# A change to a kernel

A Trainium2 kernel in raw Bass. Each change is traced through the code before it is run; then its result is given, and at the end why.

## The inputs

From the reference program:

~~~python
kernel_name = 'mk_adj_resnorm_d2_adj_r2_2b12ed'
_drawn_inputs = setup_inputs
def setup_inputs(seed: int=0):
    np.random.seed(seed)
    _w = jnp.asarray
    def _rec_inputs():
        import jax
        import jax.numpy as jnp
        _gk = jax.random.key(seed)
        x = -0.000929 + 1 * jax.random.normal(jax.random.fold_in(_gk, 1), (2048, 128), jnp.float32)
        _w = (1.0 + jnp.arange(2048, dtype=jnp.float32)) ** (-0.5)
        _w = _w / _w.mean()
        _pij = jnp.clip(0.000976562 * _w[:, None] * _w[None, :], 0.0, 1.0)
        _a = jax.random.uniform(jax.random.fold_in(_gk, 2), (2048, 2048)) < _pij
        _a = jnp.logical_or(_a, jnp.eye(2048, dtype=bool))
        _af = _a.astype(jnp.float32)
        _af = _af * jax.random.uniform(jax.random.fold_in(_gk, 3), (2048, 2048), jnp.float32, 0.05, 1)
        adj = _af
        return (x, adj)
    x, adj = _rec_inputs()
    def _L0_gnn_setup():
        import jax, jax.numpy as jnp
        import numpy as np
        N = 4096
        D = 128
        key = jax.random.key(seed)
        kx, ka, kw1, kw2 = jax.random.split(key, 4)
        x = jax.random.normal(kx, (N, D), dtype=jnp.float32)
        A = jax.random.uniform(ka, (N, N), dtype=jnp.float32)
        s = 0.05
        W1 = jax.random.normal(kw1, (D, D), dtype=jnp.float32) * s
        b1 = jnp.zeros((D,), dtype=jnp.float32)
        W2 = jax.random.normal(kw2, (D, D), dtype=jnp.float32) * s
        b2 = jnp.zeros((D,), dtype=jnp.float32)
        return {'x': x, 'A': A, 'W1': W1, 'b1': b1, 'W2': W2, 'b2': b2}
    _L0_gnn_all = _L0_gnn_setup()
    _L0_gnn_in = {k: v for k, v in _L0_gnn_all.items() if k in ('W1', 'b1', 'W2', 'b2')}
    del _L0_gnn_all
    def _L1_gnn_setup():
        import jax, jax.numpy as jnp
        import numpy as np
        N = 4096
        F_IN = 128
        FILTERS = 128
        EDGE_PROB = 0.004
        key = jax.random.key(seed)
        k_x, k_a, k_w1, k_w2, k_w3 = jax.random.split(key, 5)
        x = jax.random.normal(k_x, (N, F_IN), dtype=jnp.float32)
        A = (jax.random.uniform(k_a, (N, N)) < EDGE_PROB).astype(jnp.float32)
        scale = 1.0 / np.sqrt(F_IN)
        W1 = jax.random.normal(k_w1, (F_IN, FILTERS), dtype=jnp.float32) * scale
        W2 = jax.random.normal(k_w2, (F_IN, FILTERS), dtype=jnp.float32) * scale
        W3 = jax.random.normal(k_w3, (F_IN, FILTERS), dtype=jnp.float32) * scale
        return {'x': x, 'A': A, 'W1': W1, 'W2': W2, 'W3': W3}
    _L1_gnn_all = _L1_gnn_setup()
    _L1_gnn_in = {k: v for k, v in _L1_gnn_all.items() if k in ('W1', 'W2', 'W3')}
    del _L1_gnn_all
    return {'x': x, 'adj': adj, 'L0_gnn_W1': _L0_gnn_in['W1'], 'L0_gnn_b1': _L0_gnn_in['b1'], 'L0_gnn_W2': _L0_gnn_in['W2'], 'L0_gnn_b2': _L0_gnn_in['b2'], 'L1_gnn_W1': _L1_gnn_in['W1'], 'L1_gnn_W2': _L1_gnn_in['W2'], 'L1_gnn_W3': _L1_gnn_in['W3']}
def setup_inputs(seed=0):
    import zlib
    import numpy as np
    out = dict(_drawn_inputs(seed))
    spreads = {'L0_gnn_b1': (0.0, 0.1), 'L0_gnn_b2': (0.0, 0.1)}
    factors = {}
    for name, (base, spread) in spreads.items():
        noise = np.random.default_rng([zlib.crc32(name.encode()), seed]).standard_normal(out[name].shape)
        drawn = base * np.exp(spread * noise) if base else spread * noise
        out[name] = jnp.asarray(drawn.astype(out[name].dtype))
    for name, factor in factors.items():
        out[name] = (out[name] * factor).astype(out[name].dtype)
    return out
~~~

## The kernel

This version passes the check below. Lines that stand in the diff are not repeated here, as marked.

~~~python
from contextlib import ExitStack
import concourse.bass as bass
from concourse import mybir
P = 128
N = 2048
D = 128
TILES = N // P
CHUNK = 512
CHUNKS = N // CHUNK
TPC = CHUNK // P
# ... lines 11 to 63 stand in the diff
            at = place[0]
            size = 4
            for n in shape[1:]:
                size *= n
            place[0] += (size + 31) // 32 * 32
            return nc.alloc_sbuf_tensor_at(name, shape, dt, offset=at)
        def psum(name, shape, dt=F32):
            return ctx.enter_context(nc.psum_tensor(name, shape, dt))
# ... lines 72 to 77 stand in the diff
        ring_high = sb("ring_high", [P, RING, CHUNK], F32R)
        ring_low = sb("ring_low", [P, RING, CHUNK], F32R)
        operand_high = sb("operand_high", [P, 2, TILES, D], F32R)
        operand_low = sb("operand_low", [P, 2, TILES, D], F32R)
# ... lines 82 to 122 stand in the diff
        last_hop_groups = [slice(c * TPC, (c + 1) * TPC) for c in range(CHUNKS - 1)]
# ... lines 124 to 163 stand in the diff
        def _(pool):
            nc.gpsimd.memset(ident[:], 0.0).then_inc(ident_zero, 1)
            pool.wait_ge(ident_zero, 1)
            nc.gpsimd.affine_select(out=ident[:], in_=ident[:], compare_op=ALU.not_equal, fill=1.0, base=0,
# ... lines 168 to 282 stand in the diff
            def evacuate(hop, c):
# ... lines 284 to 451 stand in the diff
    from concourse.bass_utils import run_bass_kernel_spmd
# ... lines 453 to 462 stand in the diff
    ins = [nc.dram_tensor(name, a.shape, F32, kind="ExternalInput").ap() for name, a in arrays.items()]
    out_rows = nc.dram_tensor("out_rows", (P, TILES, D), F32, kind="ExternalOutput").ap()
    graph_layers(nc, *ins, out_rows)
    r = run_bass_kernel_spmd(nc, [arrays], core_ids=[0])
    return np.asarray(r.results[0]["out_rows"]).transpose(1, 0, 2).reshape(N, D)
~~~

## The check

Each version is built for the chip and then run in the instruction-level simulator with its race detector on. The run must end, and the outputs must be finite and agree with the reference within bounds. A version can fail by a data race, a semaphore race, a deadlock, NaN or inf, wrong values, a read of memory that it has not written, or a refusal by the build. The simulator fills memory that was never written with NaN and refuses most reads of bytes that still belong to an earlier tile. The race detector takes semaphore waits and drains, with what follows from them, as order. Queue order serves between TensorE's matmuls and transposes, except in the row-tile case below; on another engine it does not order a compute instruction's write after an earlier compute instruction's read, whatever the distance. It also counts as data races, when nothing orders them, two engines on one PSUM bank and 32-partition quadrant, reads included; two matmuls from different row tiles of one tiling mode into one bank and quadrant; and two Pool instructions in which different Q7 cores both read or both write the same 16 partitions, the cores being counted from each operand's start partition. A wait on an engine's compute instruction covers its earlier compute instructions. Most reads of SBUF or PSUM bytes last written under another tensor's name are refused, padding included.

## Change 1, to the kernel above

~~~diff
--- before.py
+++ after.py
@@ -11,53 +11,59 @@
 GROUPS = 4
 STREAMED = TILES // GROUPS - 1
 BLOCKS = GROUPS * STREAMED
-STEPS = CHUNKS * TILES
-STREAMS = CHUNKS * BLOCKS
 RING = 4
 HOPS = 5
 NORMED = (1, 4)
-WEIGHTED = (0, 2, 3, 4)
-TURNED = (1, 2, 3)
-NORM_STEPS = 4
 HALVES = 2
 EPS = 1e-5
+WIDE = TILES
+X_GROUPS = ((0, 1), (1, 4), (4, 8), (8, 12), (12, 16))
+WARM = 9
 F32 = mybir.dt.float32
 F32R = mybir.dt.float32r
 ALU = mybir.AluOpType
 ACT = mybir.ActivationFunctionType
-W1, W2, B1, B2 = 0, D, 2 * D, 2 * D + 1
-V1 = B2 + 1
-V2, V3, PARAMS = V1 + D, V1 + 2 * D, V1 + 3 * D
-def hop_order(hop):
-    if hop == 0:
-        return [(c, k) for c in range(CHUNKS) for k in range(TILES)]
+W2, B1, B2 = 0, D, D + 1
+V3 = B2 + 1
+PARAMS = V3 + D
+def tile_order(hop):
+    if hop != 2:
+        return [(hop, c, k) for c in range(CHUNKS) for k in range(TILES)]
     early = TILES - TPC
-    order = [(c, k) for c in (0, 1) for k in range(early)]
-    order += [(c, k) for c in (0, 1) for k in range(early, TILES)]
-    return order + [(c, k) for c in (2, 3) for k in range(TILES)]
-ORDER = [hop_order(hop) for hop in range(HOPS)]
-POST_AFTER = (4, 8, 4, 4)
-LIFT_AFTER, SECOND_AFTER = 3, 7
+    order = [(hop, c, k) for c in (0, 1) for k in range(early)]
+    order += [(hop, c, k) for c in (0, 1) for k in range(early, TILES)]
+    return order + [(hop, c, k) for c in (2, 3) for k in range(TILES)]
+def wide_after(hop, c):
+    return {(2, 0): 9, (2, 1): 11}.get((hop, c), 7)
+def all_steps():
+    order = [step for hop in range(HOPS) for step in tile_order(hop)]
+    after = {order.index((hop, c, TILES - 1)) + wide_after(hop, c): (hop, c, WIDE)
+             for hop in (2, 3) for c in range(CHUNKS)}
+    steps = []
+    for at, step in enumerate(order):
+        steps.append(step)
+        if at in after:
+            steps.append(after[at])
+    return steps
+STEPS = all_steps()
 def streamed(k):
     return k % (STREAMED + 1) != STREAMED
 def end_of(hop, c):
-    return hop * STEPS + ORDER[hop].index((c, TILES - 1)) + 1
+    return STEPS.index((hop, c, TILES - 1)) + 1
 def post_step(hop, c):
-    return end_of(hop, c) + (SECOND_AFTER if hop == 0 else POST_AFTER[c])
-def lift_step(c):
-    return end_of(0, c) + LIFT_AFTER
-def streams_before(step):
-    hop, at = min(step // STEPS, HOPS - 1), step
-    return hop * STREAMS + sum(streamed(k) for _, k in ORDER[hop][:at - hop * STEPS])
+    return end_of(hop, c) + (8 if (hop, c) == (2, 1) else 4)
+BEFORE = [0]
+for _, _, _k in STEPS:
+    BEFORE.append(BEFORE[-1] + streamed(_k))
+ITEMS = BEFORE[-1]
+OVERHANG = 8
 def chunk_ends(n):
     return [(hop, c) for hop in range(HOPS) for c in range(CHUNKS)
-            if (hop, c) != (HOPS - 1, CHUNKS - 1) and streams_before(end_of(hop, c)) + RING == n]
-def lifts(n):
-    return [c for c in range(CHUNKS) if streams_before(lift_step(c)) + RING == n]
+            if (hop, c) != (HOPS - 1, CHUNKS - 1) and BEFORE[end_of(hop, c)] + RING == n]
 def posts(n, later):
     return [(hop, c) for hop in range(HOPS) for c in range(CHUNKS)
-            if (hop, c) != (HOPS - 1, CHUNKS - 1) and streams_before(post_step(hop, c)) + RING + later == n]
-def graph_layers(nc: bass.Bass, a_t, x_rows, params, out_rows):
+            if (hop, c) != (HOPS - 1, CHUNKS - 1) and BEFORE[post_step(hop, c)] + RING + later == n]
+def graph_layers(nc: bass.Bass, a_t, lead_in, x_rows, params, lifts, out_rows):
     with ExitStack() as ctx:
         place = [2048]
         def sb(name, shape, dt=F32):
@@ -72,6 +78,8 @@
         def sem(name):
             return ctx.enter_context(nc.semaphore(name))
         adj = sb("adj", [P, CHUNKS, BLOCKS, CHUNK])
+        lead_blocks = range(BLOCKS - 5, BLOCKS)
+        lead = nc.alloc_sbuf_tensor_at("lead", [P, 1 + TILES, D], F32, offset=place[0] - 5 * CHUNK * 4)
         resident_high = sb("resident_high", [P, CHUNKS, GROUPS, CHUNK], F32R)
         resident_raw = nc.alloc_sbuf_tensor_at("resident_raw", [P, CHUNKS, GROUPS, CHUNK], F32, offset=place[0])
         resident_low = sb("resident_low", [P, CHUNKS, GROUPS, CHUNK], F32R)
@@ -82,41 +90,52 @@
         nodes = sb("nodes", [P, TILES, D])
         chunk_t = sb("chunk_t", [P, CHUNK])
         par = sb("par", [P, PARAMS])
+        lift_high = sb("lift_high", [P, 2, D], F32R)
+        lift_raw = nc.alloc_sbuf_tensor_at("lift_raw", [P, 2, D], F32, offset=place[0])
+        lift_low = sb("lift_low", [P, 2, D], F32R)
         ident = sb("ident", [P, P])
         stats = sb("stats", [P, TPC, 6])
         moments = sb("moments", [P, TPC, 2])
         variance = sb("variance", [P, TPC])
+        neg_mean = sb("neg_mean", [P, TPC])
         exponent = sb("exponent", [P, TPC])
         rstd = sb("rstd", [P, TPC])
-        sums = psum("sums", [P, CHUNKS, CHUNK])
-        lifted = psum("lifted", [P, CHUNK])
+        shift = sb("shift", [P, TPC])
+        filters = psum("filters", [P, CHUNKS, CHUNK])
+        pair = psum("pair", [P, 2, CHUNK])
         turned = psum("turned", [P, TPC, D])
         weighted = psum("weighted", [P, TPC, D])
         adj_in = [[sem(f"adj_in{c}_{n}") for n in range(BLOCKS)] for c in range(CHUNKS)]
         resident_in = [[sem(f"resident_in{c}_{j}") for j in range(GROUPS)] for c in range(CHUNKS)]
-        x_in = [sem(f"x_in{g}") for g in range(CHUNKS)]
+        lead_sems = [sem(f"lead_in{g}") for g in range(len(X_GROUPS))]
         layer_0_in = sem("layer_0_in")
+        x_in = sem("x_in")
+        lifts_in = sem("lifts_in")
         layer_1_in = sem("layer_1_in")
         ident_zero = sem("ident_zero")
         ident_ready = sem("ident_ready")
+        first_multiplied = sem("first_multiplied")
         high_ready = sem("high_ready")
         low_ready = sem("low_ready")
         high_used = sem("high_used")
         low_used = sem("low_used")
         resident_high_ready = sem("resident_high_ready")
         resident_low_ready = sem("resident_low_ready")
+        lift_high_ready = sem("lift_high_ready")
+        lift_low_ready = sem("lift_low_ready")
         chunk_summed = sem("chunk_summed")
         chunk_evacuated = sem("chunk_evacuated")
-        chunk_lifted = sem("chunk_lifted")
-        chunk_relued = sem("chunk_relued")
         post_multiplied = sem("post_multiplied")
         operand_high_ready = sem("operand_high_ready")
         operand_low_ready = sem("operand_low_ready")
-        products_added = sem("products_added")
         residual_added = sem("residual_added")
-        norm_step = sem("norm_step")
+        stats_ready = sem("stats_ready")
+        moments_ready = sem("moments_ready")
+        variance_ready = sem("variance_ready")
         exponent_ready = sem("exponent_ready")
         rstd_ready = sem("rstd_ready")
+        shift_ready = sem("shift_ready")
+        normalised = sem("normalised")
         out_stored = sem("out_stored")
         block = ctx.enter_context(nc.Block())
         half_tiles = TPC // HALVES
@@ -124,40 +143,52 @@
         last_hop_groups += [slice(t, t + half_tiles) for t in range(TILES - TPC, TILES, half_tiles)]
         last_banks = [weighted, turned]
         whole_groups = len(NORMED) * CHUNKS - 1
-        def measured(n):
-            if isinstance(n, int) and n > whole_groups:
-                return measured(n - 1) + NORM_STEPS - 1
-            return n * NORM_STEPS + 3
-        def applied(n):
-            if n < whole_groups:
-                return n * NORM_STEPS + NORM_STEPS
-            return measured(whole_groups + HALVES - 1) + n - whole_groups + 1
-        def added(hop, c):
-            return (hop - 2) * CHUNKS + c + 1
+        def sums_of(hop, c):
+            if hop in (0, 1, 4):
+                return filters[:, c, :]
+            if hop == 2:
+                return filters[:, 3, :] if c == 2 else pair[:, c % 3, :]
+            return pair[:, (c + 1) % 2, :]
+        def operands(hop, c):
+            return len(X_GROUPS) + hop * CHUNKS + c + 1
+        def residuals(hop, c):
+            return NORMED.index(hop) * CHUNKS + c + 1
+        def x_bank(g):
+            return turned if g % 2 else weighted
         @block.sync
         def _(sp):
             def load(c, k):
                 j, i = k // (STREAMED + 1), k % (STREAMED + 1)
                 if i < STREAMED:
                     n = j * STREAMED + i
+                    if c == CHUNKS - 1 and n == lead_blocks[0]:
+                        sp.wait_ge(first_multiplied, len(X_GROUPS))
                     sp.dma_start(adj[:, c, n, :], a_t[c, :, k, :]).then_inc(adj_in[c][n], 16)
                 else:
                     sp.dma_start(resident_raw[:, c, j, :], a_t[c, :, k, :]).then_inc(resident_in[c][j], 16)
-            for k in range(TILES):
-                if k % TPC == 0:
-                    g = k // TPC
-                    part = slice(g * TPC, (g + 1) * TPC)
-                    sp.dma_start(nodes[:, part, :], x_rows[:, part, :]).then_inc(x_in[g], 16)
+            def lead_part(g):
+                first, last = X_GROUPS[g]
+                part = slice(first + (g > 0), last + 1)
+                sp.dma_start(lead[:, part, :], lead_in[:, part, :]).then_inc(lead_sems[g], 16)
+            lead_part(0)
+            for k in range(1, TILES):
+                if k == 1:
+                    lead_part(1)
+                elif k % TPC == 2 and k // TPC + 2 < len(X_GROUPS):
+                    lead_part(k // TPC + 2)
+                elif k == TILES - TPC:
+                    sp.dma_start(par[:, W2:V3], params[:, W2:V3]).then_inc(layer_0_in, 16)
                 load(0, k)
-            sp.dma_start(par[:, W1:V1], params[:, W1:V1]).then_inc(layer_0_in, 16)
             for c in range(1, CHUNKS):
                 for k in range(TILES):
                     if streamed(k):
                         sp.wait_ge(adj_in[c - 1][k // (STREAMED + 1) * STREAMED + k % (STREAMED + 1)], 16)
                     load(c, k)
-            sp.dma_start(par[:, V1:], params[:, V1:]).then_inc(layer_1_in, 16)
+            sp.dma_start(nodes[:], x_rows[:]).then_inc(x_in, 16)
+            sp.dma_start(lift_raw[:], lifts[:]).then_inc(lifts_in, 16)
+            sp.dma_start(par[:, V3:], params[:, V3:]).then_inc(layer_1_in, 16)
             for n, tiles in enumerate(last_hop_groups):
-                sp.wait_ge(norm_step, applied(CHUNKS + n))
+                sp.wait_ge(normalised, CHUNKS + n + 1)
                 sp.dma_start(out_rows[:, tiles, :], nodes[:, tiles, :]).then_inc(out_stored, 16)
             sp.wait_ge(out_stored, 16 * len(last_hop_groups))
         @block.gpsimd
@@ -168,115 +199,109 @@
                                     pattern=[[-1, P]], channel_multiplier=1).then_inc(ident_ready, 1)
             nc.gpsimd.memset(exponent[:], -0.5).then_inc(exponent_ready, 1)
             pool.wait_ge(exponent_ready, 1)
-            for n in range(whole_groups):
-                pool.wait_ge(norm_step, measured(n))
-                nc.gpsimd.tensor_tensor(rstd[:], variance[:], exponent[:], ALU.pow).then_inc(rstd_ready, 1)
-            for half in range(HALVES):
-                part = slice(half * half_tiles, (half + 1) * half_tiles)
-                pool.wait_ge(norm_step, measured(whole_groups + half))
+            def root(n, part):
+                pool.wait_ge(variance_ready, n + 1)
                 nc.gpsimd.tensor_tensor(rstd[:, part], variance[:, part], exponent[:, part], ALU.pow
                                         ).then_inc(rstd_ready, 1)
+            for n in range(whole_groups):
+                if n:
+                    pool.wait_ge(normalised, n)
+                root(n, slice(0, TPC))
+                pool.wait_ge(rstd_ready, n + 1)
+                nc.gpsimd.tensor_tensor(shift[:], neg_mean[:], rstd[:], ALU.mult).then_inc(shift_ready, 1)
+            pool.wait_ge(normalised, whole_groups)
+            for half in range(HALVES):
+                root(whole_groups + half, slice(half * half_tiles, (half + 1) * half_tiles))
         @block.tensor
         def _(pe):
-            def lift(c):
-                pe.wait_ge(chunk_evacuated, c + 1)
-                if c == 0:
-                    pe.wait_ge(layer_0_in, 16)
-                else:
-                    pe.wait_ge(chunk_relued, c)
-                nc.tensor.matmul(lifted[:], par[:, W1:W1 + D], chunk_t[:], start=True, stop=True
-                                 ).then_inc(chunk_lifted, 1)
-            def weighted_free(hop, c):
-                if hop == 0 and c > 0:
-                    pe.wait_ge(operand_low_ready, CHUNKS + c)
-                elif hop == 2 and c == 0:
-                    pe.wait_ge(operand_low_ready, 2 * CHUNKS)
-                elif hop >= 2:
-                    pe.wait_ge(products_added, added(hop, c) - 1)
-            def turned_free(hop, c):
-                if hop == 1 and c > 0:
-                    pe.wait_ge(residual_added, c)
-                elif hop == 2 and c == 0:
+            def first_products(g):
+                pe.wait_ge(lead_sems[g], 16)
+                if g >= 2:
+                    pe.wait_ge(operand_low_ready, g - 1)
+                first, last = X_GROUPS[g]
+                for t in range(first, last):
+                    done = nc.tensor.matmul(x_bank(g)[:, t - first, :], lead[:, 1 + t, :], lead[:, 0, :],
+                                            start=True, stop=True)
+                done.then_inc(first_multiplied, 1)
+            def bank_free(hop, c):
+                if hop == 0 and c == 0:
+                    pe.wait_ge(operand_low_ready, len(X_GROUPS))
+                elif hop in (0, 2, 3) and c > 0:
+                    pe.wait_ge(operand_low_ready, operands(hop, c - 1))
+                elif hop in NORMED and c > 0:
+                    pe.wait_ge(residual_added, residuals(hop, c - 1))
+                elif hop == 2:
                     pe.wait_ge(residual_added, CHUNKS)
-                elif hop >= 2:
-                    pe.wait_ge(operand_low_ready, (hop + 1) * CHUNKS + c)
             def post(hop, c):
-                if hop == 0:
-                    pe.wait_ge(chunk_relued, c + 1)
-                else:
-                    pe.wait_ge(chunk_evacuated, hop * CHUNKS + c + 1)
-                if hop == 1 and c == 0:
-                    pe.wait_ge(ident_ready, 1)
-                if hop == 2 and c == 0:
+                pe.wait_ge(chunk_evacuated, hop * CHUNKS + c + 1)
+                if (hop, c) == (3, 0):
                     pe.wait_ge(layer_1_in, 16)
-                if hop in WEIGHTED:
-                    weighted_free(hop, c)
-                if hop in TURNED:
-                    turned_free(hop, c)
+                bank_free(hop, c)
                 for t in range(TPC):
                     tile = chunk_t[:, t * P:(t + 1) * P]
-                    if hop in TURNED:
+                    if hop in (0, 3):
+                        w = V3 if hop else W2
+                        last = nc.tensor.matmul(weighted[:, t, :], tile, par[:, w:w + D], start=True, stop=True)
+                    else:
                         last = nc.tensor.transpose(turned[:, t, :], tile, ident[:])
-                    if hop in WEIGHTED:
-                        w = {0: W2, 2: V1, 3: V2, 4: V3}[hop]
-                        last = nc.tensor.matmul(weighted[:, t, :], tile, par[:, w:w + D], start=True, stop=True)
                 last.then_inc(post_multiplied, 1)
-            def low_product(hop, n, c, k):
+            def tile_products(hop, c, k, n):
                 j, i = k // (STREAMED + 1), k % (STREAMED + 1)
+                if k == WIDE:
+                    bank = filters[:, c, :]
+                    y_high, y_low = lift_high[:, hop - 2, :], lift_low[:, hop - 2, :]
+                    first, last = hop == 2, False
+                    if (hop, c) == (2, 0):
+                        pe.wait_ge(lift_low_ready, 1)
+                else:
+                    bank = sums_of(hop, c)
+                    y_high, y_low = operand_high[:, hop % 2, k, :], operand_low[:, hop % 2, k, :]
+                    first, last = k == 0 and hop != 4, k == TILES - 1
                 if i < STREAMED:
-                    a_low = ring_low[:, n % RING, :]
+                    a_high, a_low = ring_high[:, n % RING, :], ring_low[:, n % RING, :]
+                    pe.wait_ge(high_ready, n + 1)
+                else:
+                    a_high, a_low = resident_high[:, c, j, :], resident_low[:, c, j, :]
+                    if hop == 0:
+                        pe.wait_ge(resident_high_ready, c * GROUPS + j + 1)
+                nc.tensor.matmul(bank, y_low, a_high, start=first, stop=False)
+                used = nc.tensor.matmul(bank, y_high, a_high, start=False, stop=False)
+                if i < STREAMED:
+                    used.then_inc(high_used, 1)
                     pe.wait_ge(low_ready, n + 1)
-                else:
-                    a_low = resident_low[:, c, j, :]
-                    if hop == 0:
-                        pe.wait_ge(resident_low_ready, c * GROUPS + j + 1)
-                used = nc.tensor.matmul(sums[:, c, :], operand_high[:, hop % 2, k, :], a_low,
-                                        start=False, stop=(k == TILES - 1))
+                elif hop == 0:
+                    pe.wait_ge(resident_low_ready, c * GROUPS + j + 1)
+                used = nc.tensor.matmul(bank, y_high, a_low, start=False, stop=last)
                 if i < STREAMED:
                     used.then_inc(low_used, 1)
-                return used
-            def visits(step):
-                for c in range(CHUNKS):
-                    if lift_step(c) == step:
-                        lift(c)
-                for hop in range(HOPS):
-                    for c in range(CHUNKS):
-                        if post_step(hop, c) == step:
-                            post(hop, c)
+                if k == TILES - 1:
+                    used.then_inc(chunk_summed, 1)
+            pe.wait_ge(ident_zero, 1)
+            for _ in range(WARM):
+                nc.tensor.matmul(turned[:, 0, :], ident[:], ident[:], start=True, stop=True)
             n = 0
-            for hop in range(HOPS):
-                behind = None
-                for at, (c, k) in enumerate(ORDER[hop]):
-                    visits(hop * STEPS + at)
-                    if c == 0 and k % TPC == 0:
-                        pe.wait_ge(operand_low_ready, hop * CHUNKS + k // TPC + 1)
-                    j, i = k // (STREAMED + 1), k % (STREAMED + 1)
-                    y_high, y_low = operand_high[:, hop % 2, k, :], operand_low[:, hop % 2, k, :]
-                    if i < STREAMED:
-                        a_high = ring_high[:, n % RING, :]
-                        pe.wait_ge(high_ready, n + 1)
-                    else:
-                        a_high = resident_high[:, c, j, :]
-                        if hop == 0:
-                            pe.wait_ge(resident_high_ready, c * GROUPS + j + 1)
-                    nc.tensor.matmul(sums[:, c, :], y_high, a_high, start=(k == 0), stop=False)
-                    used = nc.tensor.matmul(sums[:, c, :], y_low, a_high, start=False, stop=False)
-                    if i < STREAMED:
-                        used.then_inc(high_used, 1)
-                    if behind is not None:
-                        low_product(hop, *behind)
-                    behind = (n, c, k)
-                    if k == TILES - 1:
-                        low_product(hop, *behind).then_inc(chunk_summed, 1)
-                        behind = None
-                    n += i < STREAMED
-            pe.wait_ge(products_added, added(HOPS - 1, CHUNKS - 1) - 1)
+            for at, (hop, c, k) in enumerate(STEPS):
+                for h in range(HOPS):
+                    for chunk in range(CHUNKS):
+                        if (h, chunk) != (HOPS - 1, CHUNKS - 1) and post_step(h, chunk) == at:
+                            post(h, chunk)
+                if hop == 0 and c == 0:
+                    for g, (first, _) in enumerate(X_GROUPS):
+                        if max(first - 2, 0) == k or (first == 1 and k == 0):
+                            first_products(g)
+                    for g, (first, _) in enumerate(X_GROUPS):
+                        if first == k:
+                            pe.wait_ge(operand_low_ready, g + 1)
+                elif c == 0 and k % TPC == 0 and k != WIDE:
+                    pe.wait_ge(operand_low_ready, operands(hop - 1, k // TPC))
+                tile_products(hop, c, k, n)
+                n += streamed(k)
+            pe.wait_ge(residual_added, residuals(HOPS - 1, CHUNKS - 2))
             for half in range(HALVES):
                 pe.wait_ge(chunk_evacuated, HOPS * CHUNKS + half)
                 for t in range(half_tiles):
                     k = half * half_tiles + t
-                    last = nc.tensor.matmul(last_banks[half][:, t, :], chunk_t[:, k * P:(k + 1) * P],
-                                            par[:, V3:V3 + D], start=True, stop=True)
+                    last = nc.tensor.transpose(last_banks[half][:, t, :], chunk_t[:, k * P:(k + 1) * P], ident[:])
                 last.then_inc(post_multiplied, 1)
         @block.scalar
         def _(act):
@@ -284,168 +309,185 @@
                 act.wait_ge(chunk_summed, hop * CHUNKS + c + 1)
                 if hop or c:
                     act.wait_ge(post_multiplied, hop * CHUNKS + c)
+                sums = sums_of(hop, c)
+                if hop < 2:
+                    if (hop, c) == (0, 0):
+                        act.wait_ge(layer_0_in, 16)
+                    b = B2 if hop else B1
+                    nc.scalar.activation(chunk_t[:], sums, ACT.Relu, bias=par[:, b:b + 1]).then_inc(chunk_evacuated, 1)
+                elif hop < 4:
+                    nc.scalar.activation(chunk_t[:], sums, ACT.Copy).then_inc(chunk_evacuated, 1)
+                else:
+                    nc.scalar.activation(chunk_t[:], sums, ACT.Copy, scale=1.0 / 3.0).then_inc(chunk_evacuated, 1)
+            def operand_tiles(hop, c):
+                part = slice(c * TPC, (c + 1) * TPC)
                 if hop == 1:
-                    nc.scalar.activation(chunk_t[:], sums[:, c, :], ACT.Relu, bias=par[:, B2:B2 + 1]
-                                         ).then_inc(chunk_evacuated, 1)
-                else:
-                    nc.scalar.activation(chunk_t[:], sums[:, c, :], ACT.Copy).then_inc(chunk_evacuated, 1)
-            def relu(c):
-                act.wait_ge(layer_0_in, 16)
-                act.wait_ge(chunk_lifted, c + 1)
-                nc.scalar.activation(chunk_t[:], lifted[:], ACT.Relu, bias=par[:, B1:B1 + 1]).then_inc(chunk_relued, 1)
-            def operand_tiles(hop, c):
-                if hop == 1:
-                    act.wait_ge(norm_step, (c + 1) * NORM_STEPS)
-                    source = nodes[:, c * TPC:(c + 1) * TPC, :]
+                    act.wait_ge(normalised, c + 1)
+                    source = nodes[:, part, :]
                 else:
                     act.wait_ge(post_multiplied, hop * CHUNKS + c + 1)
-                    source = weighted[:] if hop == 0 else turned[:]
-                nc.scalar.activation(operand_high[:, (hop + 1) % 2, c * TPC:(c + 1) * TPC, :], source, ACT.Copy
+                    source = turned[:] if hop == 2 else weighted[:]
+                nc.scalar.activation(operand_high[:, (hop + 1) % 2, part, :], source, ACT.Copy
                                      ).then_inc(operand_high_ready, 1)
             def x_tiles(g):
-                part = slice(g * TPC, (g + 1) * TPC)
-                act.wait_ge(x_in[g], 16)
-                nc.scalar.activation(operand_high[:, 0, part, :], nodes[:, part, :], ACT.Copy
+                first, last = X_GROUPS[g]
+                act.wait_ge(first_multiplied, g + 1)
+                nc.scalar.activation(operand_high[:, 0, first:last, :], x_bank(g)[:, 0:last - first, :], ACT.Copy
                                      ).then_inc(operand_high_ready, 1)
+            def norm_apply(hop, c):
+                act.wait_ge(shift_ready, residuals(hop, c))
+                for t in range(TPC):
+                    tile = nodes[:, c * TPC + t, :]
+                    last = nc.scalar.activation(tile, tile, ACT.Identity, bias=shift[:, t:t + 1],
+                                                scale=rstd[:, t:t + 1])
+                last.then_inc(normalised, 1)
             def visits(n):
                 for hop, c in chunk_ends(n):
                     evacuate(hop, c)
-                for c in lifts(n):
-                    relu(c)
                 for hop, c in posts(n, 0):
                     if hop in (0, 2, 3):
                         operand_tiles(hop, c)
+                for hop, c in posts(n, 5):
+                    if hop in NORMED:
+                        norm_apply(hop, c)
                 for hop, c in posts(n, 6):
                     if hop == 1:
                         operand_tiles(hop, c)
+            act.dma_start(adj[:, 0, 0, :], a_t[0, :, 0, :]).then_inc(adj_in[0][0], 16)
             n = 0
-            for hop in range(HOPS):
-                for c, k in ORDER[hop]:
-                    j, i = k // (STREAMED + 1), k % (STREAMED + 1)
-                    if hop == 0 and c == 0 and k % TPC == 0:
-                        x_tiles(k // TPC)
-                    if i < STREAMED:
-                        visits(n)
+            for hop, c, k in STEPS:
+                j, i = k // (STREAMED + 1), k % (STREAMED + 1)
+                if hop == 0 and c == 0:
+                    for g, (first, _) in enumerate(X_GROUPS):
+                        if max(first - 1, 0) == k:
+                            x_tiles(g)
+                if (hop, c, k) == (1, 2, 0):
+                    act.wait_ge(lifts_in, 16)
+                    nc.scalar.activation(lift_high[:], lift_raw[:], ACT.Copy).then_inc(lift_high_ready, 1)
+                if i < STREAMED:
+                    visits(n)
+                    if n >= RING:
+                        act.wait_ge(high_used, n - RING + 1)
+                        act.wait_ge(low_ready, n - RING + 1)
+                    if k == WIDE:
+                        act.wait_ge(chunk_summed, hop * CHUNKS + c + 1)
+                        source = sums_of(hop, c)
+                    else:
                         if hop == 0:
                             act.wait_ge(adj_in[c][j * STREAMED + i], 16)
-                        if n >= RING:
-                            act.wait_ge(high_used, n - RING + 1)
-                            act.wait_ge(low_ready, n - RING + 1)
-                        nc.scalar.activation(ring_high[:, n % RING, :], adj[:, c, j * STREAMED + i, :], ACT.Copy
-                                             ).then_inc(high_ready, 1)
-                        n += 1
-                    elif hop == 0:
-                        act.wait_ge(resident_in[c][j], 16)
-                        nc.scalar.activation(resident_high[:, c, j, :], resident_raw[:, c, j, :], ACT.Copy
-                                             ).then_inc(resident_high_ready, 1)
+                        source = adj[:, c, j * STREAMED + i, :]
+                    nc.scalar.activation(ring_high[:, n % RING, :], source, ACT.Copy).then_inc(high_ready, 1)
+                    n += 1
+                elif hop == 0:
+                    act.wait_ge(resident_in[c][j], 16)
+                    nc.scalar.activation(resident_high[:, c, j, :], resident_raw[:, c, j, :], ACT.Copy
+                                         ).then_inc(resident_high_ready, 1)
+            for n in range(ITEMS, ITEMS + OVERHANG):
+                visits(n)
             act.wait_ge(chunk_summed, HOPS * CHUNKS)
             act.wait_ge(post_multiplied, HOPS * CHUNKS - 1)
             for half in range(HALVES):
                 part = slice(half * half_tiles * P, (half + 1) * half_tiles * P)
-                nc.scalar.activation(chunk_t[:, part], sums[:, CHUNKS - 1, part], ACT.Copy).then_inc(chunk_evacuated, 1)
+                nc.scalar.activation(chunk_t[:, part], filters[:, CHUNKS - 1, part], ACT.Copy, scale=1.0 / 3.0
+                                     ).then_inc(chunk_evacuated, 1)
         @block.vector
         def _(dve):
-            def residual(c):
-                group = nodes[:, c * TPC:(c + 1) * TPC, :]
-                dve.wait_ge(post_multiplied, CHUNKS + c + 1)
-                nc.vector.tensor_tensor(group, turned[:], group, ALU.add).then_inc(residual_added, 1)
-            def add_products(hop, c):
+            def residual(hop, c):
                 group = nodes[:, c * TPC:(c + 1) * TPC, :]
                 dve.wait_ge(post_multiplied, hop * CHUNKS + c + 1)
-                if hop > 2:
-                    dve.wait_ge(products_added, added(hop - 1, c))
-                nc.vector.scalar_tensor_tensor(group, weighted[:], 1.0 / 3.0, group, ALU.mult, ALU.add
-                                               ).then_inc(products_added, 1)
+                if (hop, c) == (1, 0):
+                    dve.wait_ge(x_in, 16)
+                elif (hop, c) == (4, 0):
+                    dve.wait_ge(normalised, CHUNKS)
+                nc.vector.tensor_tensor(group, turned[:], group, ALU.add).then_inc(residual_added, 1)
             def norm_stats(tiles):
                 for t, tile in enumerate(tiles):
                     last = nc.vector.bn_stats(stats[:, t, :], nodes[:, tile, :])
-                last.then_inc(norm_step, 1)
-            def norm_moments(n, tiles, at=0):
-                dve.wait_ge(norm_step, measured(n) - 2)
-                for t in range(len(tiles)):
+                last.then_inc(stats_ready, 1)
+            def norm_moments(n, count, at=0):
+                dve.wait_ge(stats_ready, n + 1)
+                for t in range(count):
                     last = nc.vector.bn_aggr(moments[:, at + t, :], stats[:, t, :])
-                last.then_inc(norm_step, 1)
-                dve.wait_ge(norm_step, measured(n) - 1)
-                nc.vector.tensor_scalar(variance[:, at:at + len(tiles)], moments[:, at:at + len(tiles), 1], EPS, None,
-                                        ALU.add).then_inc(norm_step, 1)
-            def norm_apply(n, tiles, at=0):
-                dve.wait_ge(rstd_ready, n + 1)
-                for t, tile in enumerate(tiles):
-                    t += at
-                    last = nc.vector.tensor_scalar(nodes[:, tile, :], nodes[:, tile, :], moments[:, t, 0:1],
-                                                   rstd[:, t:t + 1], ALU.subtract, ALU.mult)
-                last.then_inc(norm_step, 1)
+                last.then_inc(moments_ready, 1)
+                dve.wait_ge(moments_ready, n + 1)
+                if n:
+                    dve.wait_ge(shift_ready, min(n, whole_groups))
+                part = slice(at, at + count)
+                nc.vector.tensor_scalar(neg_mean[:, part], moments[:, part, 0], -1.0, None, ALU.mult)
+                nc.vector.tensor_scalar(variance[:, part], moments[:, part, 1], EPS, None, ALU.add
+                                        ).then_inc(variance_ready, 1)
             def operand_tiles(hop, c):
                 part = slice(c * TPC, (c + 1) * TPC)
-                dve.wait_ge(operand_high_ready, (hop + 1) * CHUNKS + c + 1)
+                dve.wait_ge(operand_high_ready, operands(hop, c))
                 high, low = operand_high[:, (hop + 1) % 2, part, :], operand_low[:, (hop + 1) % 2, part, :]
-                source = {0: weighted[:], 1: nodes[:, part, :]}.get(hop, turned[:])
+                source = {1: nodes[:, part, :], 2: turned[:]}.get(hop, weighted[:])
                 nc.vector.tensor_tensor(low, source, high.bitcast(F32), ALU.subtract).then_inc(operand_low_ready, 1)
             def x_tiles(g):
-                part = slice(g * TPC, (g + 1) * TPC)
+                first, last = X_GROUPS[g]
                 dve.wait_ge(operand_high_ready, g + 1)
-                nc.vector.tensor_tensor(operand_low[:, 0, part, :], nodes[:, part, :],
-                                        operand_high[:, 0, part, :].bitcast(F32), ALU.subtract
+                nc.vector.tensor_tensor(operand_low[:, 0, first:last, :], x_bank(g)[:, 0:last - first, :],
+                                        operand_high[:, 0, first:last, :].bitcast(F32), ALU.subtract
                                         ).then_inc(operand_low_ready, 1)
-            def group_of(hop, c):
-                return NORMED.index(hop) * CHUNKS + c, range(c * TPC, (c + 1) * TPC)
             def visits(n):
                 for hop, c in posts(n, 0):
-                    if hop == 1:
-                        residual(c)
-                    elif hop == 4:
-                        add_products(hop, c)
-                for hop, c in posts(n, 4):
                     if hop in NORMED:
-                        norm_apply(*group_of(hop, c))
+                        residual(hop, c)
                 for hop, c in posts(n, 1):
                     if hop in (0, 2, 3):
                         operand_tiles(hop, c)
-                    elif hop == 1:
-                        dve.wait_ge(residual_added, c + 1)
-                        norm_stats(group_of(hop, c)[1])
                     else:
-                        dve.wait_ge(products_added, added(hop, c))
-                        norm_stats(group_of(hop, c)[1])
+                        dve.wait_ge(residual_added, residuals(hop, c))
+                        norm_stats(range(c * TPC, (c + 1) * TPC))
                 for hop, c in posts(n, 2):
-                    if hop in (2, 3):
-                        add_products(hop, c)
-                    elif hop in NORMED:
-                        norm_moments(*group_of(hop, c))
+                    if hop in NORMED:
+                        norm_moments(residuals(hop, c) - 1, TPC)
                 for hop, c in posts(n, 7):
                     if hop == 1:
                         operand_tiles(hop, c)
             n = 0
-            for hop in range(HOPS):
-                for c, k in ORDER[hop]:
-                    j, i = k // (STREAMED + 1), k % (STREAMED + 1)
-                    if hop == 0 and c == 0 and k % TPC == 0:
-                        x_tiles(k // TPC)
-                    if i < STREAMED:
-                        visits(n)
-                        if n >= RING:
-                            dve.wait_ge(low_used, n - RING + 1)
-                        dve.wait_ge(high_ready, n + 1)
-                        nc.vector.tensor_tensor(ring_low[:, n % RING, :], adj[:, c, j * STREAMED + i, :],
-                                                ring_high[:, n % RING, :].bitcast(F32), ALU.subtract
-                                                ).then_inc(low_ready, 1)
-                        n += 1
-                    elif hop == 0:
-                        dve.wait_ge(resident_high_ready, c * GROUPS + j + 1)
-                        nc.vector.tensor_tensor(resident_low[:, c, j, :], resident_raw[:, c, j, :],
-                                                resident_high[:, c, j, :].bitcast(F32), ALU.subtract
-                                                ).then_inc(resident_low_ready, 1)
+            for hop, c, k in STEPS:
+                j, i = k // (STREAMED + 1), k % (STREAMED + 1)
+                if hop == 0 and c == 0:
+                    for g, (first, _) in enumerate(X_GROUPS):
+                        if max(first - 1, 0) == k:
+                            x_tiles(g)
+                if (hop, c, k) == (1, 2, 0):
+                    dve.wait_ge(lift_high_ready, 1)
+                    nc.vector.tensor_tensor(lift_low[:], lift_raw[:], lift_high[:].bitcast(F32), ALU.subtract
+                                            ).then_inc(lift_low_ready, 1)
+                if i < STREAMED:
+                    visits(n)
+                    if n >= RING:
+                        dve.wait_ge(low_used, n - RING + 1)
+                    dve.wait_ge(high_ready, n + 1)
+                    source = sums_of(hop, c) if k == WIDE else adj[:, c, j * STREAMED + i, :]
+                    nc.vector.tensor_tensor(ring_low[:, n % RING, :], source, ring_high[:, n % RING, :].bitcast(F32),
+                                            ALU.subtract).then_inc(low_ready, 1)
+                    n += 1
+                elif hop == 0:
+                    dve.wait_ge(resident_high_ready, c * GROUPS + j + 1)
+                    nc.vector.tensor_tensor(resident_low[:, c, j, :], resident_raw[:, c, j, :],
+                                            resident_high[:, c, j, :].bitcast(F32), ALU.subtract
+                                            ).then_inc(resident_low_ready, 1)
+            for n in range(ITEMS, ITEMS + OVERHANG):
+                visits(n)
             groups = [range(t.start, t.stop) for t in last_hop_groups[-HALVES:]]
             for half, tiles in enumerate(groups):
                 part = nodes[:, tiles.start:tiles.stop, :]
                 dve.wait_ge(post_multiplied, HOPS * CHUNKS + half)
-                nc.vector.scalar_tensor_tensor(part, last_banks[half][:, 0:half_tiles, :], 1.0 / 3.0, part,
-                                               ALU.mult, ALU.add).then_inc(products_added, 1)
-                dve.wait_ge(products_added, added(HOPS - 1, CHUNKS - 1) + half)
+                nc.vector.tensor_tensor(part, last_banks[half][:, 0:half_tiles, :], part, ALU.add
+                                        ).then_inc(residual_added, 1)
+                dve.wait_ge(residual_added, residuals(HOPS - 1, CHUNKS - 1) + half)
                 norm_stats(tiles)
-                norm_moments(whole_groups + half, tiles, half * half_tiles)
+                norm_moments(whole_groups + half, half_tiles, half * half_tiles)
+            dve.wait_ge(normalised, whole_groups)
             for half, tiles in enumerate(groups):
-                norm_apply(whole_groups + half, tiles, half * half_tiles)
+                dve.wait_ge(rstd_ready, whole_groups + half + 1)
+                for t, tile in enumerate(tiles):
+                    t += half * half_tiles
+                    last = nc.vector.tensor_scalar(nodes[:, tile, :], nodes[:, tile, :], moments[:, t, 0:1],
+                                                   rstd[:, t:t + 1], ALU.subtract, ALU.mult)
+                last.then_inc(normalised, 1)
 def kernel(x, adj, L0_gnn_W1, L0_gnn_b1, L0_gnn_W2, L0_gnn_b2, L1_gnn_W1, L1_gnn_W2, L1_gnn_W3):
     import numpy as np
     import concourse.bacc as bacc
@@ -453,10 +495,11 @@
     x, adj = np.asarray(x), np.asarray(adj)
     arrays = {
         "a_t": adj.reshape(CHUNKS, CHUNK, TILES, P).transpose(0, 3, 2, 1),
+        "lead_in": np.concatenate([np.asarray(L0_gnn_W1)[:, None, :], x.T.reshape(D, TILES, P)], axis=1),
         "x_rows": x.reshape(TILES, P, D).transpose(1, 0, 2),
-        "params": np.concatenate([np.asarray(L0_gnn_W1), np.asarray(L0_gnn_W2),
-                                  np.asarray(L0_gnn_b1)[:, None], np.asarray(L0_gnn_b2)[:, None],
-                                  np.asarray(L1_gnn_W1), np.asarray(L1_gnn_W2), np.asarray(L1_gnn_W3)], axis=1),
+        "params": np.concatenate([np.asarray(L0_gnn_W2), np.asarray(L0_gnn_b1)[:, None],
+                                  np.asarray(L0_gnn_b2)[:, None], np.asarray(L1_gnn_W3)], axis=1),
+        "lifts": np.stack([np.asarray(L1_gnn_W1), np.asarray(L1_gnn_W2)], axis=1),
     }
     arrays = {name: np.ascontiguousarray(a) for name, a in arrays.items()}
     nc = bacc.Bacc("TRN2", target_bir_lowering=False, num_devices=1, dynamic_dma_scratch_size=1024)
~~~

### Trace

1. Diff, in order.
 - Constants: STEPS becomes a list with eight WIDE steps (k = 16) for hops 2 and 3. BEFORE, ITEMS and OVERHANG are new.
 - Buffers: `lead` overlays the tail of `adj`. `lift_raw` overlays `lift_low`. `neg_mean` and `shift` are new, and `par` shrinks.
 - PSUM: `filters` has 4 banks, `pair` 2, `turned` 1, `weighted` 1.
 - Semaphores: norm_step is split, and first_multiplied, the lift ones and the lead ones are new.
 - sync: lead parts, late `nodes` and lifts.
 - gpsimd: rstd, then shift.
 - tensor: warm-up matmuls on `ident`, x·W1 products, wide steps, new bank_free; the old ident_ready wait sits in a removed block.
 - scalar: bias and scale in evacuation, wide high parts, norm_apply.
 - vector: residual, moments, wide low parts, final halves.
 - host: new arrays.

2. Space. Start 2048, adj 98304, residents 65536, rings 16384, operands 32768, nodes 8192, chunk_t 2048: 225280. par is 258·4 = 1032, padded to 1056; lifts 2048; ident 512; stats 96; six small tensors at 32 give 192. The total is 229184 against 224 KiB = 229376. It fits. PSUM is 4+2+1+1 = 8 banks.

3. Is `lead` overwritten while PE reads it? It holds 17·512 = 8704 bytes, starting at chunk 3, block 7. `load(3, 9)` has n = 7 and waits `first_multiplied` for 5, and later blocks follow on the same sequencer. Each block is rewritten under `adj` before its conversion waits `adj_in`. That closes it. `lift_low` overwrites `lift_raw` elementwise, and `lift_raw` is not read afterwards.

4. First products. Groups 0 and 1 run at k=0, group 2 at k=2, group 3 at k=6, group 4 at k=10. Reuse of `weighted` by group 2 waits `operand_low_ready` 1, group 3 on `turned` waits 2, and group 4 waits 3. The readers of each bank are finished.

5. Wide steps. Hop 2's chunks end at order positions 155, 159, 175 and 191, so the wides fall at STEPS indices 165, 172, 185 and 202; hop 3's fall at 219, 236, 253 and 270. Do ACT and DVE meet on one PSUM bank? For (2,0), evacuation is visited at BEFORE[156]+4 and the wide item is +7; for (2,2) the item is +6. Evacuation therefore precedes the wide high copy, and DVE waits `high_ready` of that item. pair[0] is restarted by (2,3) at index 178, after the wide at 165 waited `low_ready`. filters[3], lent to (2,2), is restarted at 202, after 185. All of these are ordered.

6. Accumulation. The wide of hop 2 has start=True on filters[c], hop 3's wide and hop 4 do not, and hop 4's chunk 3 begins after index 270. The result is (Ax)W1 + (A²x)W2 + A((A²x)W3), scaled by 1/3. The algebra holds.

7. Normalisation. Pool waits `variance_ready` n+1, writes `rstd`, waits it, then writes `shift`; ACT waits `shift_ready`. Pool's next write waits `normalised` n. DVE's next `variance` write waits `shift_ready`. At the end DVE waits `normalised` 7 before its own increments to 8 and 9, and SP waits 5 to 9. The last norm_apply, for (4,2), falls at n = ITEMS, inside the overhang. Nothing is left open here.

8. `ident` on Pool. The lines are `nc.gpsimd.memset(ident[:], 0.0).then_inc(ident_zero, 1)`, `pool.wait_ge(ident_zero, 1)`, then `affine_select(out=ident[:], in_=ident[:], ...)` with `.then_inc(ident_ready, 1)`. The new PE lines are `pe.wait_ge(ident_zero, 1)` and nine `nc.tensor.matmul(turned[:, 0, :], ident[:], ident[:], ...)`. Does anything keep the nine reads apart from the affine_select write? Both sides become ready on the same event, ident_zero = 1. Pool waits for nothing from PE, and PE does not wait for `ident_ready`. The Trainium skill's overview states that engines run independently and are ordered only by semaphores. PE reads all 128×128 words of `ident` while Pool rewrites them in place, with no order either way. This is a data race on SBUF. The values are harmless, because group 1 overwrites turned[:, 0, :] with start=True, but the detector goes by accesses.

9. Is `ident_ready` waited anywhere later? The old post held `if hop == 1 and c == 0: pe.wait_ge(ident_ready, 1)`; the new post waits only `chunk_evacuated`, `layer_1_in` for (3,0) and bank_free. No other printed line waits on `ident_ready`. Could an indirect path cover transpose (1,0)? Pool's later increments are `exponent_ready`, `rstd_ready` and `shift_ready`; the first is waited on by Pool alone, and the others begin only after `variance_ready` 1, which itself follows post(1,0). So the first transpose's read of `ident` is also unordered with the affine_select write, although far apart in time.

10. Remaining waits. Post (2,1) at index 168 needs the operand low of (2,0), visited at BEFORE[160]+5; BEFORE[168] is BEFORE[160]+7, so the ring cannot block it. Hop 2's k=12 at index 152 needs a visit at BEFORE[132]+11, and 15 items lie between. No cycle appears.

11. Weighing. Space, bank reuse, wide steps and norm counters hold up. The warm-up reads of `ident` against Pool's affine_select are unordered on every schedule and come at the very start; the missing `ident_ready` wait repeats the fault at hop 1. The forecast is a data race report on `ident`.

Verdict before the run: it fails with a data race (chance of passing: 3 in 100).

### Result

The version failed with a data race.

~~~text
RaceCondition: Single-core race (core 0)
WRITE(ident_64) without proper synchronization with prior op READ(ident_64) which is PE instruction #9, but this WRITE is only synchronized with PE instructions through #0.
Prior Instruction I-254 :  PE Matmult out=[dt.float32@turned_set:[[512, 128], [1, 128]]] in=[dt.float32@ident_64_set:[[128, 128], [1, 128]], dt.float32@ident_64_set:[[128, 128], [1, 128]]] start_tensor_calc=True stop_tensor_calc=True tile_size=(128, 128) tile_position=(0, 0) 
Current Instruction I-199 :  PL TensorScalarAffineSelect out=[dt.float32@ident_64_set:[[128, 128], [1, 128]]] in=[R[Pool_val_1065353216_200], dt.float32@ident_64_set:[[128, 128], [1, 128]]] base=0 pattern=[[-1, 128]] channel_multiplier=1 compare_op=AluOpType.not_equal fill_value=nan  update:S[ident_ready]++1
~~~

## Trying a fix

Step 8 found this: the message sets Pool's `affine_select` write I-199 to `ident` against warm-up matmul I-254, PE instruction #9, with PE ordered only through #0. Step 9's unordered transposes need the same `ident_ready` wait; placed before the warm-up, it covers both.

~~~diff
--- before.py
+++ after.py
@@ -277,5 +277,5 @@
                 if k == TILES - 1:
                     used.then_inc(chunk_summed, 1)
-            pe.wait_ge(ident_zero, 1)
+            pe.wait_ge(ident_ready, 1)
             for _ in range(WARM):
                 nc.tensor.matmul(turned[:, 0, :], ident[:], ident[:], start=True, stop=True)
~~~

Pool increments `ident_ready` when the `affine_select` is done, and PE now waits for it before its first read of `ident`. Every later transpose follows in the same queue. Pool waits for nothing from PE there, so no cycle arises, and no space or count changes. The remaining risk is a second fault hidden behind this early stop, in the wide steps or bank reuse; a recount of their waits found none. Chance of passing: 90 in 100.

The patched version passed the check.

The pass confirms that waiting for `ident_ready` before the warm-up cures the fault, for the nine matmuls and for the later transposes in the same queue; the patched version was not run on a chip. It adds no more order than the reads of `ident` need. It gives up the overlap of the warm-up with `affine_select`, and the first products queue behind that wait too. The printed code shows no other place to mend.

## Why change 1 failed

The rule that decides the case is that a read and a write of the same bytes on two engines need order between them, from a semaphore wait or what follows from one, and that a read of the finished buffer needs a wait that covers its last write. The unordered pair is a race by the check; the Trainium skill's overview also says that engines are ordered only by semaphores. Before the change, PE's first read of `ident` was the transpose of hop 1, and `pe.wait_ge(ident_ready, 1)` stood before it.

For the reported pair only the checker objects: group 1's matmul overwrites `turned[:, 0, :]` with `start=True` and nothing reads the warm-up result. Harm from the missing `ident_ready` wait at the transposes is not run and unlikely, since all of hop 0 and the first 20 steps of hop 1 lie between: the first transpose is issued at step 84.

The trace in hindsight. The forecast before the first run was right, and step 8 decided it. Recounting gives the same 229184 bytes, wide indices 165, 172, 185, 202, 219, 236, 253 and 270, and step 10's counts of 7 and 15 items, against visits at 5 and 11. Step 9's missing `ident_ready` wait was not reported, because the run stopped earlier; the patched version supplies it with the same line. That version leaves the space layout, bank loans, wide steps and norm counters as they were, so its pass settles those doubts for the simulator.

To carry over. When instructions, warm-up matmuls included, read a buffer that another engine is still building in stages, check that their wait covers the last write of the bytes they read and not only the first, or that the later write waits for these reads. When a post block is rewritten, list the waits it carried, here the one on `ident_ready`.
